# A change to a kernel

A Trainium2 kernel in raw Bass. Each change is traced through the code before it is run; then its result is given, and at the end why.

## The inputs

From the reference program:

~~~python
kernel_name = 'mk_cond_resid_d2_seqx_r8_14b6c7'
~~~

The reference program's inputs, by name, type and shape:

~~~text
x: float32 [64, 32, 512]
itok_B_6_15: int32 [64]
itok_B_3_7: int32 [64]
L0_cond_base_weight: float32 [512, 512]
L0_cond_base_bias: float32 [512]
L0_cond_lora_A_w: float32 [32, 16, 512]
L0_cond_lora_B_w: float32 [32, 512, 16]
L1_cond_A: float32 [8, 512, 16]
L1_cond_B: float32 [8, 16, 512]
~~~

## The kernel

This version passes the check below.

~~~python
from contextlib import ExitStack
import concourse.bass as bass
from concourse import mybir
F32 = mybir.dt.float32
F32R = mybir.dt.float32r
I32 = mybir.dt.int32
U32 = mybir.dt.uint32
ALU = mybir.AluOpType
ACT = mybir.ActivationFunctionType
P = 128
B, S, D = 64, 32, 512
R = 16
N0, N1 = 32, 8
C = D // P
NB = P // S
NBLK = B * S // P
SLOTS = 3
WARM_UPS = 8
L0, L1 = 0, 1
HI, LO = 0, 1
GROUPS = (N0 + N1) * R // P
G_COL, BB_COL = D, D + P
ROW = BB_COL + 4
X_GROUPS = ((0, 1), (1, 2), (2, 3), (3, 4), (4, 6), (6, 8), (8, 12), (12, 16))
GATHERS = 4
ROW_BLOCKS = 3
def two_lora_layers(nc, x, ids0, ids1, weight, bias, lora_a, lora_b, l1_a, l1_b, out):
    x_squares_of = x.rearrange("b s (g e) -> g s b e", g=P // S)
    x_blocks = x.rearrange("(k a) s d -> k (a s) d", a=NB)
    out_blocks = out.rearrange("(k a) s d -> k (a s) d", a=NB)
    ctx = ExitStack()
    with ctx:
        def sb(name, shape, dtype=F32):
            return ctx.enter_context(nc.sbuf_tensor(name, shape, dtype))
        def sem(name):
            return ctx.enter_context(nc.semaphore(name))
        ids = sb("ids", [1, 2, B], I32)
        ids_all = sb("ids_all", [P, 2, NBLK, NB], I32)
        w_rows = sb("w_rows", [P, C, D])
        w_chunks = sb("w_chunks", [P, C, C, P])
        a_rows = sb("a_rows", [P, C, D])
        bw_rows = sb("bw_rows", [P, P, R])
        a1_rows = sb("a1_rows", [N1 * C, P, R])
        b1_rows = sb("b1_rows", [P, D])
        bias_all = sb("bias_all", [P, D])
        x_rows = sb("x_rows", [P, ROW_BLOCKS, D])
        x_squares = sb("x_squares", [P, B, P])
        ident = sb("ident", [P, P])
        batch_mask = sb("batch_mask", [P, NB, S])
        wd = sb("wd", [P, 2, C, P + D + P], F32R)
        table0_rounded = sb("table0_rounded", [P, N0, 2, C, R], F32R)
        table1_rounded = sb("table1_rounded", [P, N1, 2, C, R], F32R)
        bw_cols = sb("bw_cols", [P, C, N0 * R])
        b1_cols = sb("b1_cols", [P, C, P])
        bw_by_rank = sb("bw_by_rank", [P, R, P])
        a1_by_rank = sb("a1_by_rank", [N1 * C, R, P])
        row_ends = sb("row_ends", [P, GROUPS, ROW - D])
        ids_all_f = sb("ids_all_f", [P, 2, NBLK, NB])
        rank_mask = sb("rank_mask", [P, 2, NB])
        row_of_rank = sb("row_of_rank", [P, 2, NB], I32)
        row_of_rank_f = sb("row_of_rank_f", [P, 2, NB])
        row_terms = sb("row_terms", [P, NBLK, 2, NB])
        row_sums = sb("row_sums", [P, NBLK])
        rows = sb("rows", [P, NBLK], U32)
        bias_b1_terms = sb("bias_b1_terms", [P, D])
        gathered_rows = sb("gathered_rows", [P, GATHERS, ROW])
        xt = sb("xt", [P, 2, C, 2, P], F32R)
        up_rows = sb("up_rows", [P, 2, 2, D], F32R)
        g_sel = sb("g_sel", [P, 2, NB, 2, R])
        u_own = sb("u_own", [P, P])
        u_sel = sb("u_sel", [P, 2, 2, P], F32R)
        warm = sb("warm", [P, P])
        y = sb("y", [P, SLOTS, D])
        psum = ctx.enter_context(nc.psum_tensor("psum", [P, 8, D], F32))
        banks = [psum[:, i, :] for i in range(8)]
        HALF = D // 2
        SLOT_BANK = (3, 5, 1)
        U, XT = banks[0], banks[7]
        u_blocks = U[:, P:2 * P]
        u_now = U[:, 0:P]
        W_LEFT, D_AT, U_AT = (0, P), (P + D, 0), ((1, HALF), (0, 0))
        def bank_of(k, half):
            return banks[SLOT_BANK[k % SLOTS] + half]
        def products(k):
            at, left = SLOT_BANK[k % SLOTS], W_LEFT[k % 2]
            return psum[:, at:at + 2, left:left + HALF]
        def u_of(k):
            half, left = U_AT[k % 2]
            return bank_of(k, half)[:, left:left + P]
        by_rank_dram = nc.dram_tensor("by_rank", (GROUPS * P, ROW), F32, kind="Internal").ap()
        ids_in, ids_all_in, a_in, bw_in = sem("ids_in"), sem("ids_all_in"), sem("a_in"), sem("bw_in")
        w_in = [sem("w_in_first"), sem("w_in_second")]
        a1_in, b1_in, bias_in = sem("a1_in"), sem("b1_in"), sem("bias_in")
        table_stored = sem("table_stored")
        x_loaded = [sem(f"x_loaded_{g}") for g in range(len(X_GROUPS))]
        gathered = [sem(f"gathered_{s}") for s in range(GATHERS)]
        y_stored = [sem(f"y_stored_{s}") for s in range(SLOTS)]
        pool_step, zeros_ready = sem("pool_step"), sem("zeros_ready")
        ident_ready, masks_ready = sem("ident_ready"), sem("masks_ready")
        bw_by_rank_ready, a1_by_rank_ready = sem("bw_by_rank_ready"), sem("a1_by_rank_ready")
        rows_step, rows_ready, warm_ready = sem("rows_step"), sem("rows_ready"), sem("warm_ready")
        filled, act_drained, dve_drained = sem("filled"), sem("act_drained"), sem("dve_drained")
        w_plus, w_chunked, ids_f_ready = sem("w_plus"), sem("w_chunked"), sem("ids_f_ready")
        bias_b1_step, bias_b1_ready = sem("bias_b1_step"), sem("bias_b1_ready")
        xt_filled, u_filled, gh_filled, out_filled = sem("xt_filled"), sem("u_filled"), sem("gh_filled"), sem("out_filled")
        xt_hi_ready, xt_lo_ready = sem("xt_hi_ready"), sem("xt_lo_ready")
        sel0_ready, sel1_ready = sem("sel0_ready"), sem("sel1_ready")
        up_hi_ready, up_ready = sem("up_hi_ready"), sem("up_ready")
        g_ready = sem("g_ready")
        u_blocks_ready, u_own_ready = sem("u_blocks_ready"), sem("u_own_ready")
        u_hi_ready, u_ready = sem("u_hi_ready"), sem("u_ready")
        y_ready = sem("y_ready")
        FILL_BANK = {"w0": 1, "w1": 2, "w2": 5, "w3": 6, "b1": 0, "c1_0": 4, "bw0": 0, "bw1": 1, "bw2": 2,
                     "bw3": 5, "c1_1": 6, "g": 0, "a0": 1, "a1": 2, "a2": 5, "a3": 4}
        FILLS = list(FILL_BANK)
        ACT_DRAINS = ["w0", "w1", "w2", "w3", "c1_0", "c1_1", "g", "a0", "a1", "a2", "a3"]
        DVE_DRAINS = ["w0", "w1", "b1", "w2", "w3", "bw0", "bw1", "bw2", "bw3", "c1_0", "c1_1",
                      "a0", "a1", "a2", "a3"]
        def fill_of(name):
            return banks[FILL_BANK[name]]
        def wait_filled(engine, name):
            engine.wait_ge(filled, FILLS.index(name) + 1)
        def wait_drained(engine, name):
            if name in ACT_DRAINS:
                engine.wait_ge(act_drained, ACT_DRAINS.index(name) + 1)
            if name in DVE_DRAINS:
                engine.wait_ge(dve_drained, DVE_DRAINS.index(name) + 1)
        def chunk(rows_of, c):
            return rows_of.rearrange("p (m c) -> p c m", c=C)[:, c, :]
        def x_group(k):
            return [g for g, (first, end) in enumerate(X_GROUPS) if first <= k < end][0]
        def store_by_rank(queue, by_rank_part, n, row, c):
            view = by_rank_dram[row:row + n * R, c * P:(c + 1) * P].rearrange("(n r) o -> n r o", r=R)
            queue.dma_start(view, by_rank_part[bass.ds(c, n, step=C), :, :]).then_inc(table_stored, 16)
        block = ctx.enter_context(nc.Block())
        @block.sync
        def _(sp):
            def load_x(group):
                first, end = X_GROUPS[group]
                if first < ROW_BLOCKS:
                    sp.dma_start(x_rows[:, first, :], x_blocks[first, :, :]).then_inc(x_loaded[group], 16)
                    return
                for g in range(P // S):
                    sp.dma_start(x_squares[g * S:(g + 1) * S, first * NB:end * NB, :],
                                 x_squares_of[g, :, first * NB:end * NB, :]).then_inc(x_loaded[group], 16)
            w_view = weight.rearrange("(c p) d -> p c d", p=P)
            def load_w(half):
                oc = slice(half * C // 2, (half + 1) * C // 2)
                sp.dma_start(w_rows[:, oc, :], w_view[:, oc, :]).then_inc(w_in[half], 16)
            load_w(0)
            load_x(0)
            load_w(1)
            sp.dma_start(b1_rows[:, :], l1_b.rearrange("n r d -> (n r) d")).then_inc(b1_in, 16)
            sp.dma_start(bw_rows[:, :, :], lora_b.rearrange("n (c p) r -> (n c) p r", p=P)).then_inc(bw_in, 16)
            sp.dma_start(a1_rows[:, :, :], l1_a.rearrange("n (c p) r -> (n c) p r", p=P)).then_inc(a1_in, 16)
            load_x(1)
            sp.dma_start(a_rows[:, :, :], lora_a.rearrange("(g n) r d -> (n r) g d", g=C)).then_inc(a_in, 16)
            load_x(2)
            sp.wait_ge(bw_by_rank_ready, 2)
            for c in range(C):
                store_by_rank(sp, bw_by_rank, N0, 0, c)
            sp.wait_ge(a1_by_rank_ready, 1)
            for c in range(C):
                store_by_rank(sp, a1_by_rank, N1, N0 * R, c)
            sp.wait_ge(zeros_ready, 2)
            sp.wait_ge(bias_b1_ready, 1)
            wait_drained(sp, "g")
            sp.dma_start(by_rank_dram.rearrange("(g p) c -> p g c", p=P)[:, :, D:ROW], row_ends[:, :, :]).then_inc(table_stored, 16)
            load_x(3)
            for k in range(NBLK - 1):
                if k in (0, 1, 3, 6):
                    load_x(4 + (0, 1, 3, 6).index(k))
                sp.wait_ge(y_ready, k + 1)
                sp.dma_start(out_blocks[k, :, :], y[:, k % SLOTS, :]).then_inc(y_stored[k % SLOTS], 16)
            for half in range(2):
                cols = slice(half * HALF, (half + 1) * HALF)
                sp.wait_ge(y_ready, NBLK + half)
                sp.dma_start(out_blocks[NBLK - 1, :, cols], y[:, (NBLK - 1) % SLOTS, cols],
                             ).then_inc(y_stored[(NBLK - 1) % SLOTS], 16)
            for s in range(SLOTS):
                stores = len(range(s, NBLK, SLOTS)) + (s == (NBLK - 1) % SLOTS)
                sp.wait_ge(y_stored[s], 16 * stores)
        def adapters_of(engine, k, layer):
            _, values = nc.values_load_multi_w_load_instructions(
                ids[0:1, layer, k * NB:(k + 1) * NB], engines=[engine.engine], min_val=0,
                max_val=(N0, N1)[layer] - 1,
                skip_runtime_bounds_check_because="the inputs index the adapter tables")
            return values
        @block.gpsimd
        def _(pool):
            nc.gpsimd.memset(ident[:, :], 0.0).then_inc(pool_step, 1)
            nc.gpsimd.memset(rank_mask[:, :, :], 1.0).then_inc(pool_step, 1)
            nc.gpsimd.memset(batch_mask[:, :, :], 1.0).then_inc(pool_step, 1)
            nc.gpsimd.memset(g_sel[:, :, :, :, :], 0.0).then_inc(pool_step, 1)
            pool.wait_ge(pool_step, 4)
            nc.gpsimd.affine_select(out=ident[:, :], in_=ident[:, :], compare_op=ALU.not_equal, fill=1.0,
                                    base=0, pattern=[[-1, P]], channel_multiplier=1).then_inc(ident_ready, 1)
            nc.gpsimd.iota(row_of_rank[:, :, :], pattern=[[(N0 - 1) * R, 2], [-2 * R, NB]], base=0,
                           channel_multiplier=1).then_inc(pool_step, 1)
            bands = ((rank_mask[:, :, :], [[-R, 2], [-2 * R, NB]], [[R, 2], [2 * R, NB]], R),
                     (batch_mask[:, :, :], [[-S, NB], [0, S]], [[S, NB], [0, S]], S))
            for band, below, above, height in bands:
                nc.gpsimd.affine_select(out=band, in_=band, compare_op=ALU.is_ge, fill=0.0, base=0,
                                        pattern=below, channel_multiplier=1).then_inc(pool_step, 1)
            pool.wait_ge(pool_step, 7)
            pool.wait_ge(ident_ready, 1)
            for band, below, above, height in bands:
                nc.gpsimd.affine_select(out=band, in_=band, compare_op=ALU.is_ge, fill=0.0, base=height - 1,
                                        pattern=above, channel_multiplier=-1).then_inc(masks_ready, 1)
            for s in range(2):
                nc.gpsimd.affine_select(out=g_sel[:, s, :, :, :], in_=g_sel[:, s, :, :, :],
                                        compare_op=ALU.not_equal, fill=1.0, base=0, pattern=[[-1, P]],
                                        channel_multiplier=1).then_inc(masks_ready, 1)
            nc.gpsimd.memset(row_ends[:, :, BB_COL - D:ROW - D], 0.0).then_inc(zeros_ready, 1)
            nc.gpsimd.tensor_copy(row_ends[:, GROUPS - 1, 0:P], ident[:, :]).then_inc(zeros_ready, 1)
            for oc in range(C - 1):
                pool.wait_ge(w_plus, oc + 1)
                nc.gpsimd.tensor_copy(w_chunks[:, oc, :, :],
                                      w_rows[:, oc, :].rearrange("p (m c) -> p c m", c=C)).then_inc(w_chunked, 1)
            pool.wait_ge(a1_in, 16)
            nc.gpsimd.tensor_copy(a1_by_rank[:, :, :], a1_rows[:, :, :].rearrange("p o r -> p r o")).then_inc(a1_by_rank_ready, 1)
            pool.wait_ge(bias_in, 16)
            pool.wait_ge(b1_in, 16)
            nc.gpsimd.tensor_tensor(out=bias_b1_terms[:, :], in0=b1_rows[:, :], in1=bias_all[:, :],
                                    op=ALU.mult).then_inc(bias_b1_step, 1)
            pool.wait_ge(ids_f_ready, 1)
            pool.wait_ge(masks_ready, 1)
            nc.gpsimd.tensor_copy(row_of_rank_f[:, :, :], row_of_rank[:, :, :]).then_inc(rows_step, 1)
            pool.wait_ge(rows_step, 1)
            for layer in (L0, L1):
                nc.gpsimd.tensor_tensor(
                    out=row_terms[:, :, layer, :], in0=ids_all_f[:, layer, :, :],
                    in1=row_of_rank_f[:, layer, :].unsqueeze(1).to_broadcast([P, NBLK, NB]),
                    op=ALU.add).then_inc(rows_step, 1)
            pool.wait_ge(rows_step, 3)
            for layer in (L0, L1):
                nc.gpsimd.tensor_tensor(
                    out=row_terms[:, :, layer, :], in0=row_terms[:, :, layer, :],
                    in1=rank_mask[:, layer, :].unsqueeze(1).to_broadcast([P, NBLK, NB]),
                    op=ALU.mult).then_inc(rows_step, 1)
            pool.wait_ge(rows_step, 5)
            nc.gpsimd.tensor_tensor(out=row_terms[:, :, L0, :], in0=row_terms[:, :, L0, :],
                                    in1=row_terms[:, :, L1, :], op=ALU.add).then_inc(rows_step, 1)
            pool.wait_ge(rows_step, 6)
            nc.gpsimd.tensor_tensor(out=row_terms[:, :, L0, 0:2], in0=row_terms[:, :, L0, 0:2],
                                    in1=row_terms[:, :, L0, 2:4], op=ALU.add).then_inc(rows_step, 1)
            pool.wait_ge(rows_step, 7)
            nc.gpsimd.tensor_tensor(out=row_sums[:, :].unsqueeze(2), in0=row_terms[:, :, L0, 0:1],
                                    in1=row_terms[:, :, L0, 1:2], op=ALU.add).then_inc(rows_step, 1)
            pool.wait_ge(rows_step, 8)
            nc.gpsimd.tensor_copy(rows[:, :], row_sums[:, :]).then_inc(rows_ready, 1)
            def gather(k):
                if k >= GATHERS:
                    pool.wait_ge(up_ready, k - GATHERS + 1)
                    pool.wait_ge(g_ready, k - GATHERS + 1)
                    pool.wait_ge(u_own_ready, k - GATHERS + 1)
                nc.gpsimd.indirect_dma_start(out=gathered_rows[:, k % GATHERS, :], out_offset=None, in_=by_rank_dram[:, :],
                                             in_offset=bass.IndirectOffsetOnAxis(ap=rows[:, k:k + 1], axis=0),
                                             ).then_inc(gathered[k % GATHERS], 16)
            def g_select(k):
                n1 = adapters_of(pool, k, L1)
                pool.wait_ge(gathered[k % GATHERS], 16 * (k // GATHERS) + 16)
                if k >= 2:
                    pool.wait_ge(gh_filled, k - 1)
                for b in range(NB):
                    last = nc.gpsimd.tensor_tensor(
                        out=g_sel[:, k % 2, b, L1, :], in0=gathered_rows[:, k % GATHERS, bass.ds(n1[b] * R + G_COL, R)],
                        in1=batch_mask[:, b, 0:R], op=ALU.mult)
                last.then_inc(g_ready, 1)
            def up_low(k):
                pool.wait_ge(up_hi_ready, k + 1)
                nc.gpsimd.tensor_tensor(out=up_rows[:, k % 2, LO, :], in0=gathered_rows[:, k % GATHERS, 0:D],
                                        in1=up_rows[:, k % 2, HI, :], op=ALU.subtract).then_inc(up_ready, 1)
            pool.wait_ge(rows_ready, 1)
            pool.wait_ge(ids_in, 32)
            pool.wait_ge(masks_ready, 4)
            pool.wait_ge(table_stored, (2 * C + 1) * 16)
            gather(0)
            gather(1)
            gather(2)
            for k in range(NBLK):
                g_select(k)
                up_low(k)
                if k + 3 < NBLK:
                    gather(k + 3)
        HALVES = ((HI, HI), (HI, LO), (LO, HI))
        @block.tensor
        def _(pe):
            pe.wait_ge(warm_ready, 1)
            for _ in range(WARM_UPS):
                nc.tensor.matmul(XT[:, 0:P], warm[:, :], warm[:, :], start=True, stop=True)
            pe.wait_ge(ident_ready, 1)
            def w_fill(oc):
                pe.wait_ge(w_plus, oc + 1)
                for c in range(C):
                    last = nc.tensor.transpose(fill_of(f"w{oc}")[:, c * P:(c + 1) * P],
                                               chunk(w_rows[:, oc, :], c), ident[:, :])
                last.then_inc(filled, 1)
            def c1_chunk(c):
                at = fill_of(f"c1_{c // 2}")[:, (c % 2) * P:(c % 2 + 1) * P]
                for oc in range(C):
                    last = nc.tensor.matmul(at, w_chunks[:, oc, c, :], b1_cols[:, oc, :],
                                            start=(oc == 0), stop=(oc == C - 1))
                if c % 2 == 1:
                    last.then_inc(filled, 1)
            def base(k, chunks, with_d=True, halves=range(2)):
                left = W_LEFT[k % 2]
                regions = [(left, left + HALF, P), (left, left + HALF, P + HALF)]
                if with_d:
                    at_half, at = U_AT[k % 2]
                    start = min(at, left)
                    regions[at_half] = (start, start + HALF + P, min(D_AT[k % 2], P + at_half * HALF))
                for c in chunks:
                    for n, (x_part, w_part) in enumerate(HALVES):
                        for half in halves:
                            start, end, col = regions[half]
                            last = nc.tensor.matmul(bank_of(k, half)[:, start:end], xt[:, k % 2, c, x_part, :],
                                                    wd[:, w_part, c, col:col + end - start],
                                                    start=(c == 0 and n == 0), stop=(c == C - 1 and n == 2))
                if with_d and C - 1 in chunks and U_AT[k % 2][0] in halves:
                    last.then_inc(u_filled, 1)
            def x_fill(k):
                if k >= 1:
                    pe.wait_ge(xt_lo_ready, k)
                pe.wait_ge(x_loaded[x_group(k)], 16)
                for c in range(C):
                    last = nc.tensor.transpose(XT[:, c * P:(c + 1) * P], chunk(x_rows[:, k, :], c), ident[:, :])
                last.then_inc(xt_filled, 1)
            def wait_x(k):
                pe.wait_ge(xt_hi_ready, k + 1)
                pe.wait_ge(xt_lo_ready, k + 1)
            def wait_d(k):
                pe.wait_ge(sel0_ready, k + 1)
                pe.wait_ge(sel1_ready, k + 1)
            def wait_slot(k):
                if k >= SLOTS:
                    pe.wait_ge(y_ready, k - SLOTS + 1)
            def add_gh(k):
                pe.wait_ge(u_own_ready, k + 1)
                pe.wait_ge(g_ready, k + 1)
                nc.tensor.matmul(u_now, g_sel[:, k % 2, :, :, :], u_own[:, :],
                                 start=True, stop=True).then_inc(gh_filled, 1)
            def up(k, by_half=False):
                pe.wait_ge(up_ready, k + 1)
                pe.wait_ge(u_ready, k + 1)
                for half in range(2):
                    for u_part, r_part in HALVES:
                        last = nc.tensor.matmul(products(k)[:, half, :], u_sel[:, k % 2, u_part, :],
                                                up_rows[:, k % 2, r_part, half * HALF:(half + 1) * HALF],
                                                start=False, stop=True, skip_group_check=True)
                    if half == 1 or by_half:
                        last.then_inc(out_filled, 1)
            for oc in (0, 1):
                w_fill(oc)
            x_fill(0)
            for oc in (2, 3):
                w_fill(oc)
            pe.wait_ge(b1_in, 16)
            for c in range(C):
                last = nc.tensor.transpose(fill_of("b1")[:, c * P:(c + 1) * P], b1_rows[:, c * P:(c + 1) * P],
                                           ident[:, :])
            last.then_inc(filled, 1)
            wait_x(0)
            wait_drained(pe, "w1")
            base(0, range(C), halves=[0])
            wait_drained(pe, "b1")
            pe.wait_ge(w_chunked, C)
            c1_chunk(0)
            c1_chunk(1)
            pe.wait_ge(bw_in, 16)
            for q, earlier in enumerate(("b1", "w0", "w1", "w2")):
                wait_drained(pe, earlier)
                for r in range(4):
                    last = nc.tensor.transpose(fill_of(f"bw{q}")[:, r * P:(r + 1) * P], bw_rows[:, :, 4 * q + r],
                                               ident[:, :])
                last.then_inc(filled, 1)
            x_fill(1)
            wait_drained(pe, "w3")
            c1_chunk(2)
            c1_chunk(3)
            wait_drained(pe, "bw3")
            for g in range(4):
                for oc in range(C):
                    last = nc.tensor.matmul(fill_of("g")[:, g * P:(g + 1) * P], bw_cols[:, oc, g * P:(g + 1) * P],
                                            b1_cols[:, oc, :], start=(oc == 0), stop=(oc == C - 1))
            last.then_inc(filled, 1)
            pe.wait_ge(a_in, 16)
            for g, earlier in enumerate(("bw1", "bw2", "bw3", "c1_0")):
                wait_drained(pe, earlier)
                for c in range(C):
                    last = nc.tensor.transpose(fill_of(f"a{g}")[:, c * P:(c + 1) * P],
                                               chunk(a_rows[:, g, :], c), ident[:, :])
                last.then_inc(filled, 1)
            wait_x(1)
            wait_drained(pe, "c1_1")
            base(1, range(C), halves=[1])
            x_fill(2)
            wait_drained(pe, "a3")
            wait_d(0)
            base(0, range(C), halves=[1])
            wait_d(1)
            base(1, range(C), halves=[0])
            wait_x(2)
            base(2, range(C), halves=[0])
            add_gh(0)
            wait_d(2)
            base(2, [0, 1], halves=[1])
            up(0)
            base(2, [2, 3], halves=[1])
            add_gh(1)
            for k in range(3, NBLK - 1):
                wait_x(k)
                wait_d(k)
                wait_slot(k)
                base(k, [0])
                if k == 3:
                    up(1)
                    base(k, [1])
                add_gh(k - 1)
                base(k, range(2 if k == 3 else 1, C))
                up(k - 1)
            k = NBLK - 1
            wait_x(k)
            wait_d(k)
            wait_slot(k)
            d_half, other_half = U_AT[k % 2][0], 1 - U_AT[k % 2][0]
            base(k, [0], halves=[d_half])
            add_gh(k - 1)
            base(k, range(1, C), halves=[d_half])
            base(k, range(0, C - 1), halves=[other_half])
            add_gh(k)
            up(k - 1)
            base(k, [C - 1], halves=[other_half])
            up(k, by_half=True)
        def by_adapter(g):
            return fill_of(f"a{g}").rearrange("p (c n r) -> p n c r", c=C, r=R)
        def w_columns(part, oc):
            return wd[:, part, :, P + oc * P:P + (oc + 1) * P]
        def c1_by_adapter(h):
            return fill_of(f"c1_{h}")[:, 0:D // 2].rearrange("p (c n r) -> p n c r", c=C // 2, r=R)
        def chunked(bank):
            return bank.rearrange("p (c m) -> p c m", c=C)
        def selected(k, b, layer):
            col = D_AT[k % 2] + (b * 2 + layer) * R
            return wd[:, :, :, col:col + R]
        @block.scalar
        def _(act):
            def copy(dst, src):
                return nc.scalar.activation(dst, src, ACT.Copy)
            def xt_high(k):
                act.wait_ge(xt_filled, k + 1)
                if k >= 2:
                    act.wait_ge(u_filled, k - 1)
                copy(xt[:, k % 2, :, HI, :], chunked(XT)).then_inc(xt_hi_ready, 1)
            def select(k, layer, n=None):
                ready, table = ((sel0_ready, table0_rounded), (sel1_ready, table1_rounded))[layer]
                if k >= 2:
                    act.wait_ge(u_filled, k - 1)
                n = n or adapters_of(act, k, layer)
                for b in range(NB):
                    last = copy(selected(k, b, layer), table[:, bass.ds(n[b], 1), :, :, :])
                last.then_inc(ready, 1)
            def up_high(k):
                act.wait_ge(gathered[k % GATHERS], 16 * (k // GATHERS) + 16)
                if k >= 2:
                    act.wait_ge(out_filled, k - 1)
                copy(up_rows[:, k % 2, HI, :], gathered_rows[:, k % GATHERS, 0:D]).then_inc(up_hi_ready, 1)
            def u_high(k):
                act.wait_ge(gh_filled, k + 1)
                if k >= 2:
                    act.wait_ge(out_filled, k - 1)
                copy(u_sel[:, k % 2, HI, :], u_now).then_inc(u_hi_ready, 1)
            for layer, ids_of in ((L0, ids0), (L1, ids1)):
                act.dma_start(ids[0:1, layer, :], ids_of.rearrange("(a k) -> a k", a=1)).then_inc(ids_in, 16)
            def w_high(oc):
                wait_filled(act, f"w{oc}")
                copy(w_columns(HI, oc), chunked(fill_of(f"w{oc}"))).then_inc(act_drained, 1)
            w_high(0)
            w_high(1)
            xt_high(0)
            w_high(2)
            w_high(3)
            for layer, ids_of in ((L0, ids0), (L1, ids1)):
                act.dma_start(ids_all[:, layer, :, :].rearrange("p k b -> p (k b)"),
                              ids_of.rearrange("(a k) -> a k", a=1).to_broadcast([P, B])).then_inc(ids_all_in, 16)
            act.dma_start(bias_all[:, :], bias.rearrange("(a n) -> a n", a=1).to_broadcast([P, D])).then_inc(bias_in, 16)
            act.wait_ge(ids_in, 32)
            first = {(k, layer): adapters_of(act, k, layer) for k in range(2) for layer in (L0, L1)}
            act.wait_ge(bw_in, 16)
            copy(bw_by_rank[:, 0:R // 2, :], bw_rows[:, :, 0:R // 2].rearrange("p o r -> p r o")).then_inc(bw_by_rank_ready, 1)
            def c1_high(h):
                wait_filled(act, f"c1_{h}")
                chunks = slice(h * C // 2, (h + 1) * C // 2)
                copy(table1_rounded[:, :, HI, chunks, :], c1_by_adapter(h)).then_inc(act_drained, 1)
            c1_high(0)
            xt_high(1)
            c1_high(1)
            wait_drained(act, "c1_1")
            select(0, L1, first[0, L1])
            select(1, L1, first[1, L1])
            wait_filled(act, "g")
            copy(row_ends[:, 0:N0 * R // P, 0:P], fill_of("g").rearrange("p (g m) -> p g m", m=P)).then_inc(act_drained, 1)
            for g in range(4):
                wait_filled(act, f"a{g}")
                copy(table0_rounded[:, g * 8:g * 8 + 8, HI, :, :], by_adapter(g)).then_inc(act_drained, 1)
            wait_drained(act, "a3")
            select(0, L0, first[0, L0])
            select(1, L0, first[1, L0])
            xt_high(2)
            select(2, L0)
            select(2, L1)
            up_high(0)
            xt_high(3)
            u_high(0)
            select(3, L0)
            up_high(1)
            select(3, L1)
            u_high(1)
            up_high(2)
            for k in range(3, NBLK - 1):
                select(k + 1, L0)
                select(k + 1, L1)
                u_high(k - 1)
                xt_high(k + 1)
                up_high(k)
            u_high(NBLK - 2)
            up_high(NBLK - 1)
            u_high(NBLK - 1)
        @block.vector
        def _(dve):
            def low(dst, whole, high):
                return nc.vector.tensor_tensor(out=dst, in0=whole, in1=high, op=ALU.subtract)
            def x_turn(k):
                group = x_group(k)
                if k >= 1:
                    dve.wait_ge(xt_lo_ready, k)
                dve.wait_ge(x_loaded[group], 16 * (P // S))
                nc.vector.transpose(out=XT.rearrange("p (c b s) -> p b c s", c=C, b=NB),
                                    in_=x_squares[:, k * NB:(k + 1) * NB, :].rearrange("p b (i c) -> p b c i", c=C),
                                    ).then_inc(xt_filled, 1)
            def xt_low(k):
                dve.wait_ge(xt_hi_ready, k + 1)
                low(xt[:, k % 2, :, LO, :], chunked(XT), xt[:, k % 2, :, HI, :]).then_inc(xt_lo_ready, 1)
            def turn_u(k):
                dve.wait_ge(u_filled, k + 1)
                if k >= 1:
                    dve.wait_ge(u_own_ready, k)
                nc.vector.transpose(out=u_blocks, in_=u_of(k)).then_inc(u_blocks_ready, 1)
            def own_u(k):
                dve.wait_ge(u_blocks_ready, k + 1)
                dve.wait_ge(gathered[k % GATHERS], 16 * (k // GATHERS) + 16)
                if k >= 1:
                    dve.wait_ge(gh_filled, k)
                nc.vector.scalar_tensor_tensor(out=u_own[:, :], in0=u_blocks,
                                               scalar=gathered_rows[:, k % GATHERS, BB_COL:BB_COL + 1],
                                               in1=batch_mask[:, :, :].rearrange("p b s -> p (b s)"),
                                               op0=ALU.add, op1=ALU.mult).then_inc(u_own_ready, 1)
            def u_low(k):
                dve.wait_ge(u_hi_ready, k + 1)
                low(u_sel[:, k % 2, LO, :], u_now, u_sel[:, k % 2, HI, :]).then_inc(u_ready, 1)
            def finish(k):
                dve.wait_ge(out_filled, k + 1)
                if k >= SLOTS:
                    dve.wait_ge(y_stored[k % SLOTS], 16 * (k // SLOTS))
                nc.vector.tensor_tensor(out=y[:, k % SLOTS, :].rearrange("p (h n) -> p h n", h=2), in0=products(k),
                                        in1=bias_all[:, :].rearrange("p (h n) -> p h n", h=2),
                                        op=ALU.add).then_inc(y_ready, 1)
            nc.vector.memset(warm[:, :], 0.0).then_inc(warm_ready, 1)
            dve.wait_ge(ident_ready, 1)
            for half in range(2):
                dve.wait_ge(w_in[half], 16)
                for oc in (2 * half, 2 * half + 1):
                    diagonal = w_rows[:, oc, oc * P:(oc + 1) * P]
                    nc.vector.tensor_tensor(out=diagonal, in0=diagonal, in1=ident[:, :], op=ALU.add).then_inc(w_plus, 1)
            def w_low(oc):
                dve.wait_ge(act_drained, ACT_DRAINS.index(f"w{oc}") + 1)
                low(w_columns(LO, oc), chunked(fill_of(f"w{oc}")), w_columns(HI, oc)).then_inc(dve_drained, 1)
            w_low(0)
            w_low(1)
            xt_low(0)
            wait_filled(dve, "b1")
            nc.vector.tensor_copy(b1_cols[:, :, :], chunked(fill_of("b1"))).then_inc(dve_drained, 1)
            dve.wait_ge(w_plus, C)
            nc.vector.tensor_copy(w_chunks[:, C - 1, :, :],
                                  w_rows[:, C - 1, :].rearrange("p (m c) -> p c m", c=C)).then_inc(w_chunked, 1)
            w_low(2)
            w_low(3)
            dve.wait_ge(bw_in, 16)
            nc.vector.tensor_copy(bw_by_rank[:, R // 2:R, :],
                                  bw_rows[:, :, R // 2:R].rearrange("p o r -> p r o")).then_inc(bw_by_rank_ready, 1)
            for q in range(4):
                wait_filled(dve, f"bw{q}")
                nc.vector.tensor_copy(bw_cols[:, :, :].rearrange("p c (n r) -> p c n r", r=R)[:, :, :, 4 * q:4 * q + 4],
                                      fill_of(f"bw{q}").rearrange("p (r n c) -> p c n r", n=N0, c=C)).then_inc(dve_drained, 1)
            def c1_low(h):
                chunks = slice(h * C // 2, (h + 1) * C // 2)
                dve.wait_ge(act_drained, ACT_DRAINS.index(f"c1_{h}") + 1)
                low(table1_rounded[:, :, LO, chunks, :], c1_by_adapter(h),
                    table1_rounded[:, :, HI, chunks, :]).then_inc(dve_drained, 1)
            c1_low(0)
            xt_low(1)
            c1_low(1)
            dve.wait_ge(ids_all_in, 32)
            nc.vector.tensor_scalar(out=ids_all_f[:, :, :, :], in0=ids_all[:, :, :, :], scalar1=float(R), scalar2=None,
                                    op0=ALU.mult).then_inc(ids_f_ready, 1)
            dve.wait_ge(bias_b1_step, 1)
            dve.wait_ge(zeros_ready, 2)
            nc.vector.reduce_sum(row_ends[:, GROUPS - 1, BB_COL - D:BB_COL - D + 1], bias_b1_terms[:, :],
                                 axis=mybir.AxisListType.X).then_inc(bias_b1_ready, 1)
            for g in range(4):
                dve.wait_ge(act_drained, ACT_DRAINS.index(f"a{g}") + 1)
                low(table0_rounded[:, g * 8:g * 8 + 8, LO, :, :], by_adapter(g),
                    table0_rounded[:, g * 8:g * 8 + 8, HI, :, :]).then_inc(dve_drained, 1)
            dve.wait_ge(masks_ready, 2)
            dve.wait_ge(bias_in, 16)
            turn_u(0)
            xt_low(2)
            x_turn(3)
            own_u(0)
            xt_low(3)
            u_low(0)
            turn_u(1)
            own_u(1)
            finish(0)
            u_low(1)
            for k in range(3, NBLK):
                turn_u(k - 1)
                own_u(k - 1)
                finish(k - 2)
                if k + 1 < NBLK:
                    x_turn(k + 1)
                u_low(k - 1)
                if k + 1 < NBLK:
                    xt_low(k + 1)
            turn_u(NBLK - 1)
            own_u(NBLK - 1)
            u_low(NBLK - 1)
            finish(NBLK - 2)
            last_slot = (NBLK - 1) % SLOTS
            dve.wait_ge(y_stored[last_slot], 16 * ((NBLK - 1) // SLOTS))
            for half in range(2):
                cols = slice(half * HALF, (half + 1) * HALF)
                dve.wait_ge(out_filled, NBLK + half)
                nc.vector.tensor_tensor(out=y[:, last_slot, cols], in0=products(NBLK - 1)[:, half, :],
                                        in1=bias_all[:, cols], op=ALU.add).then_inc(y_ready, 1)
_INPUTS = ["x", "itok_B_6_15", "itok_B_3_7", "L0_cond_base_weight", "L0_cond_base_bias",
           "L0_cond_lora_A_w", "L0_cond_lora_B_w", "L1_cond_A", "L1_cond_B"]
def kernel(**inputs):
    import numpy as np
    import concourse.bacc as bacc
    from concourse.bass_utils import run_bass_kernel_spmd
    nc = bacc.Bacc("TRN2", target_bir_lowering=False, num_devices=1)
    arrays, args = {}, []
    for name in _INPUTS:
        a = np.ascontiguousarray(inputs[name])
        arrays[f"in_{name}"] = a
        args.append(nc.dram_tensor(f"in_{name}", a.shape, mybir.dt.from_np(a.dtype), kind="ExternalInput").ap())
    out = nc.dram_tensor("out", (B, S, D), F32, kind="ExternalOutput").ap()
    two_lora_layers(nc, *args, out)
    return run_bass_kernel_spmd(nc, [arrays], core_ids=[0]).results[0]["out"]
~~~

## The check

Each version is built for the chip and then run in the instruction-level simulator with its race detector on. The run must end, and the outputs must be finite and agree with the reference within bounds. A version can fail by a data race, a semaphore race, a deadlock, NaN or inf, wrong values, a read of memory that it has not written, or a refusal by the build. The simulator fills memory that was never written with NaN and refuses most reads of bytes that still belong to an earlier tile. The race detector takes semaphore waits and drains, with what follows from them, as order. Queue order serves between TensorE's matmuls and transposes, except in the row-tile case below; on another engine it does not order a compute instruction's write after an earlier compute instruction's read, whatever the distance. It also counts as data races, when nothing orders them, two engines on one PSUM bank and 32-partition quadrant, reads included; two matmuls from different row tiles of one tiling mode into one bank and quadrant; and two Pool instructions in which different Q7 cores both read or both write the same 16 partitions, the cores being counted from each operand's start partition. A wait on an engine's compute instruction covers its earlier compute instructions. Most reads of SBUF or PSUM bytes last written under another tensor's name are refused, padding included.

## Change 1, to the kernel above

~~~diff
--- before.py
+++ after.py
@@ -111,9 +111,9 @@
         u_hi_ready, u_ready = sem("u_hi_ready"), sem("u_ready")
         y_ready = sem("y_ready")
         FILL_BANK = {"w0": 1, "w1": 2, "w2": 5, "w3": 6, "b1": 0, "c1_0": 4, "bw0": 0, "bw1": 1, "bw2": 2,
-                     "bw3": 5, "c1_1": 6, "g": 0, "a0": 1, "a1": 2, "a2": 5, "a3": 4}
+                     "bw3": 5, "c1_1": 6, "a0": 1, "a1": 2, "a2": 5, "a3": 4, "g": 0}
         FILLS = list(FILL_BANK)
-        ACT_DRAINS = ["w0", "w1", "w2", "w3", "c1_0", "c1_1", "g", "a0", "a1", "a2", "a3"]
+        ACT_DRAINS = ["w0", "w1", "w2", "w3", "c1_0", "c1_1", "a0", "a1", "a2", "a3", "g"]
         DVE_DRAINS = ["w0", "w1", "b1", "w2", "w3", "bw0", "bw1", "bw2", "bw3", "c1_0", "c1_1",
                       "a0", "a1", "a2", "a3"]
         def fill_of(name):
@@ -378,12 +378,6 @@
             wait_drained(pe, "w3")
             c1_chunk(2)
             c1_chunk(3)
-            wait_drained(pe, "bw3")
-            for g in range(4):
-                for oc in range(C):
-                    last = nc.tensor.matmul(fill_of("g")[:, g * P:(g + 1) * P], bw_cols[:, oc, g * P:(g + 1) * P],
-                                            b1_cols[:, oc, :], start=(oc == 0), stop=(oc == C - 1))
-            last.then_inc(filled, 1)
             pe.wait_ge(a_in, 16)
             for g, earlier in enumerate(("bw1", "bw2", "bw3", "c1_0")):
                 wait_drained(pe, earlier)
@@ -391,15 +385,20 @@
                     last = nc.tensor.transpose(fill_of(f"a{g}")[:, c * P:(c + 1) * P],
                                                chunk(a_rows[:, g, :], c), ident[:, :])
                 last.then_inc(filled, 1)
-            wait_x(1)
-            wait_drained(pe, "c1_1")
-            base(1, range(C), halves=[1])
-            x_fill(2)
+            wait_drained(pe, "bw3")
+            for g in range(4):
+                for oc in range(C):
+                    last = nc.tensor.matmul(fill_of("g")[:, g * P:(g + 1) * P], bw_cols[:, oc, g * P:(g + 1) * P],
+                                            b1_cols[:, oc, :], start=(oc == 0), stop=(oc == C - 1))
+            last.then_inc(filled, 1)
             wait_drained(pe, "a3")
             wait_d(0)
             base(0, range(C), halves=[1])
+            wait_x(1)
+            x_fill(2)
+            wait_drained(pe, "c1_1")
             wait_d(1)
-            base(1, range(C), halves=[0])
+            base(1, range(C))
             wait_x(2)
             base(2, range(C), halves=[0])
             add_gh(0)
@@ -498,13 +497,13 @@
             wait_drained(act, "c1_1")
             select(0, L1, first[0, L1])
             select(1, L1, first[1, L1])
-            wait_filled(act, "g")
-            copy(row_ends[:, 0:N0 * R // P, 0:P], fill_of("g").rearrange("p (g m) -> p g m", m=P)).then_inc(act_drained, 1)
             for g in range(4):
                 wait_filled(act, f"a{g}")
                 copy(table0_rounded[:, g * 8:g * 8 + 8, HI, :, :], by_adapter(g)).then_inc(act_drained, 1)
             wait_drained(act, "a3")
             select(0, L0, first[0, L0])
+            wait_filled(act, "g")
+            copy(row_ends[:, 0:N0 * R // P, 0:P], fill_of("g").rearrange("p (g m) -> p g m", m=P)).then_inc(act_drained, 1)
             select(1, L0, first[1, L0])
             xt_high(2)
             select(2, L0)
@@ -613,6 +612,7 @@
                     table0_rounded[:, g * 8:g * 8 + 8, HI, :, :]).then_inc(dve_drained, 1)
             dve.wait_ge(masks_ready, 2)
             dve.wait_ge(bias_in, 16)
+            wait_drained(dve, "g")
             turn_u(0)
             xt_low(2)
             x_turn(3)
~~~

### Trace

1. The hunks, in order.
 - `FILL_BANK` and `ACT_DRAINS`: "g" moves behind "a3". This shifts the thresholds on `filled` and `act_drained`; the banks stay the same.
 - PE, hunk 2: the g matmuls (bank 0) and `wait_drained(pe, "bw3")` leave the place before the a transposes.
 - PE, hunk 3: they return after the a transposes. `base(1, ..., halves=[1])`, `x_fill(2)` and their waits move behind `base(0, ..., halves=[1])`, and block 1 becomes one `base(1, range(C))` (banks 5, 6).
 - ACT: the g copy into `row_ends` moves behind `select(0, L0)`.
 - DVE: `wait_drained(dve, "g")` is added before `turn_u(0)`.

2. Do the counts still match issue order? PE fills in the order w0, w1, w2, w3, b1, c1_0, bw0..bw3, c1_1, a0..a3, g, and `FILLS` is the same list: a0 waits for 12, a3 for 15, g for 16. ACT drains w0..w3, c1_0, c1_1, a0..a3, g: a0 is 7, a3 is 10, g is 11. `select(0, L0)` increments `sel0_ready`, not `act_drained`. `DVE_DRAINS` never held g. Both lists agree with the code.

3. Does the a loop lose order with the bw3 wait gone from before it? a0 in bank 1 waits bw1 (DVE 7), a1 in bank 2 waits bw2 (8), a2 in bank 5 waits bw3 (9), and a3 in bank 4 waits c1_0 on both engines. Each wait names the bank's last reader, so the loop closes on its own.

4. g now. It reads `bw_cols` and `b1_cols`; DVE count 9 covers all four bw copies and b1. Bank 0 last held bw0, read by the DVE copy at count 6, also covered.

5. Bank 0 is shared with `u_blocks` and `u_now`. Formerly the DVE wait for a0..a3 implied g; now a3 is `act_drained` 10 and g is 11. Can `turn_u(0)` write bank 0 while ACT still reads g? The added `wait_drained(dve, "g")` waits for 11, and that ACT copy waited `filled` 16, so the PE writes are ordered too. `add_gh(0)` writes bank 0 only after `u_own_ready` 1, which follows on DVE. Closed.

6. `row_ends`: ACT writes groups 0..3, columns 0:128; Pool writes columns 128:132 and group 4's ident; DVE writes one element of group 4. The bytes are disjoint apart from that element, and DVE waits `zeros_ready` 2. SP's `wait_drained(sp, "g")` now means 11, still the copy itself.

7. Block 0: `base(0, range(C), halves=[1])` writes bank 4, columns 0:384, after a3 is drained on both engines and `wait_d(0)`. It gives `u_filled` 1. ACT reaches `select(0, L0)` without needing g; DVE's a3 drain needs nothing later.

8. Block 1: half 0 covers bank 5, columns 0:384, from `wd` column 0; half 1 covers bank 6, columns 128:384. a2 is covered by the a3 wait, c1_1 by its own. The halves interleave, but each bank's first matmul has `start=True`; the Trainium skill's PSUM page says that clears bits only in its own bank. Later `up(1)` finds columns 128:384 of both banks set, with no other start there. Is `u_filled` bumped twice? The old half-1 call did not bump it, since `U_AT[1][0]` is 0; the single call bumps once, to 2, on the final half-1 matmul. `turn_u(1)` and `xt_high(3)` wait for 2, covering every reader of `xt` slot 1.

9. `x_fill(2)` writes bank 7 after `xt_lo_ready` 2. `xt_high(2)` then needs `xt_filled` 3 and `u_filled` 1: both halves of block 0 have been read, so overwriting `xt` slot 0 is ordered. `x_turn(3)` still waits `xt_lo_ready` 3.

10. Is there a cycle? PE: a's, g, then a3 drained, sel 1, base 0, x_fill(2), sel 2. ACT: a copies, `select(0, L0)`, g copy (filled 16, which PE has issued before waiting for sel), `select(1, L0)`, `xt_high(2)`. DVE waits 11, then `u_filled` 1, then `xt_low(2)`. SP gets g, stores the table, and Pool gathers for `own_u(0)`. `wait_x(2)` on PE needs `xt_low(2)`, which needs only g and base 0. No edge points backwards.

11. Middle and last trips, k = 8 and k = 15: their lines are untouched, and `u_filled` enters the loop at 3 as before, after base(2). Banks 1 and 2 for base(2) held a0 and a1, covered by the a3 wait.

12. No fault was found. The riskiest new access is `turn_u(0)` writing bank 0 near ACT's late g read, closed by `wait_drained(dve, "g")`. The forecast is a pass.

Verdict before the run: it passes the check (chance of passing: 95 in 100).

### Result

The version passed the check. It also gave the right result on a Trainium2 chip.

## Why change 1 passed

A near version failed with a data race:

~~~text
PsumBankConflict: PSUM bank conflict (core 0): DVE WRITE(psum) and the earlier Activation READ(psum) both use PSUM bank 0, partitions 0-31, and nothing orders them: the earlier instruction is Activation instruction #31 and engine DVE is only synchronized with Activation instructions through #30.
Prior Instruction I-1994 : ACT Activation wait:S[filled]>=16 out=[dt.float32@row_ends_set:[[660, 128], [132, 4], [1, 128]]] in=[dt.float32@psum_set:[[4096, 128], [1, 512]], 0, 1, 0] func=ActivationFunctionType.Copy  update:S[act_drained]++1
[cut]
~~~

From that version to this one:

~~~diff
--- before.py
+++ after.py
@@ -613,4 +613,5 @@
             dve.wait_ge(masks_ready, 2)
             dve.wait_ge(bias_in, 16)
+            wait_drained(dve, "g")
             turn_u(0)
             xt_low(2)
~~~

It could most easily have broken on PSUM bank 0. ACT reads the whole bank in the g copy, `fill_of("g")`, and DVE then writes `u_blocks = U[:, P:2 * P]` in the same bank in `turn_u(0)`.

In the old order g preceded a0 on ACT, so DVE's waits for the a drains covered it. Now a3 is `act_drained` 10 and g is 11, while the PE path to `u_filled` 1 needs nothing from ACT later than `select(0, L0)`, which stands ahead of the g copy. The added `wait_drained(dve, "g")` supplies 11.

The near version lacked just that line. Its message names an Activation read of bank 0 with `wait:S[filled]>=16`, writing `row_ends` and incrementing `act_drained`: the g copy. DVE was ordered through Activation #30, likely the last copy of `select(0, L0)`, and the read is #31. The message does not name the DVE write; it is likely `turn_u(0)`.

The rule is in the message and in the Trainium skill's PSUM page: two engines on one bank and quadrant must be ordered, reads included. The other moves hold: both lists follow the new issue order, and block 1 raises `u_filled` once, after both halves.

The trace in hindsight. Step 5 decided it: the a3 count of 10 no longer covers g at 11, and the added wait does. It found the risk that the near version's run shows.

Step 10 is false where it says `xt_low(2)` "needs only g and base 0". It waits for `xt_hi_ready` 3, so it also needs `x_fill(2)`, `select(1, L0)` ahead of `xt_high(2)` on ACT, and DVE's earlier waits such as `bias_b1_step`. All of these come before `wait_x(2)` on PE or do not depend on it, so there is still no cycle.

The pass settles the absence of a deadlock and the renumbered `filled` and `act_drained` thresholds. The separate chip run gave the right result.

To carry over. When a drain is moved behind others on its engine, check each later access to its PSUM bank by another engine, reads included: a wait that covered the drain through queue position may now stop one count short and need a wait of its own.
